# A change to a kernel

A Trainium2 kernel in raw Bass. Each change is traced through the code before it is run; then its result is given, and at the end why.

## The inputs

The reference program's inputs, by name, type and shape:

~~~text
x: float32 [16, 128, 128]
ctx_1024: float32 [16, 128, 128]
g_xattn: float32 [4]
g_ffn: float32 [4]
L0_xattn_W_proj: float32 [128, 128]
L0_xattn_b_proj: float32 [128]
L0_ffn_Wg: float32 [128, 8]
L0_ffn_W1: float32 [8, 128, 256]
L0_ffn_W2: float32 [8, 128, 256]
L0_ffn_W3: float32 [8, 256, 128]
L1_xattn_gamma_x: float32 [128]
L1_xattn_beta_x: float32 [128]
L1_xattn_gamma_l: float32 [128]
L1_xattn_beta_l: float32 [128]
L1_xattn_Wq: float32 [128, 512]
L1_xattn_Wkv: float32 [128, 1024]
L1_xattn_Wo: float32 [512, 128]
L1_ffn_router_w: float32 [16, 128]
L1_ffn_router_bias: float32 [16]
L1_ffn_up_proj: float32 [16, 128, 64]
L1_ffn_gate_proj: float32 [16, 128, 64]
L1_ffn_down_proj: float32 [16, 64, 128]
L1_ffn_sh_gate: float32 [128, 128]
L1_ffn_sh_up: float32 [128, 128]
L1_ffn_sh_down: float32 [128, 128]
L2_xattn_W_q: float32 [128, 128]
L2_xattn_b_q: float32 [128]
L2_xattn_W_k: float32 [128, 128]
L2_xattn_b_k: float32 [128]
L2_xattn_W_v: float32 [128, 128]
L2_xattn_b_v: float32 [128]
L2_xattn_W_out: float32 [128, 128]
L2_xattn_b_out: float32 [128]
L2_ffn_W_r: float32 [128, 128]
L2_ffn_W_k: float32 [128, 128]
L2_ffn_W_v: float32 [128, 128]
L2_ffn_mu_r: float32 [128]
L2_ffn_mu_k: float32 [128]
L3_xattn_Wq: float32 [128, 128]
L3_xattn_bq: float32 [128]
L3_xattn_Wk: float32 [128, 128]
L3_xattn_bk: float32 [128]
L3_xattn_Wv: float32 [128, 128]
L3_xattn_bv: float32 [128]
L3_xattn_Wo: float32 [128, 128]
L3_xattn_bo: float32 [128]
L3_ffn_Wr: float32 [8, 128]
L3_ffn_W1: float32 [8, 512, 128]
L3_ffn_b1: float32 [8, 512]
L3_ffn_W2: float32 [8, 128, 512]
L3_ffn_b2: float32 [8, 128]
~~~

## The kernel

This version passes the check below. Parts that the changes do not touch are left out, as marked.

~~~python
import concourse.bass as bass
from concourse import mybir
from contextlib import ExitStack
import numpy as np
FP32 = mybir.dt.float32
BF16 = mybir.dt.bfloat16
FP32R = mybir.dt.float32r
ALU = mybir.AluOpType
ACT = mybir.ActivationFunctionType
AX = mybir.AxisListType
B, T, D = 16, 128, 128
EPS = 1e-5
NH, DH = 16, 8
HG = 4
NG = NH // HG
L1H, L1D = 8, 64
L1P = L1H // 2
# ... lines 18 to 24 left out
CH = 256
# ... lines 26 to 49 left out
def split(ap, b):
    return ap.rearrange("p (a b) -> p a b", b=b)
def over(ap, n, axis):
    p, a = ap.shape
    return ap.unsqueeze(axis).broadcast_to([p, n, a] if axis == 1 else [p, a, n])
# ... lines 55 to 58 left out
def wait(eng, sem, value):
    if not isinstance(value, int) or value > 0:
        eng.wait_ge(sem, value)
# ... lines 62 to 65 left out
def walk(eng, stages):
    lags = [lag for _, lag in stages]
    lo, hi = max(lags) + 2, min(lags) + B
    pairs = (hi - lo) // 2
    def tick(t, parity):
        for stage, lag in stages:
            b = t - lag
            if not isinstance(b, int) or 0 <= b < B:
                stage(b, (parity + lag) % 2)
    for t in range(min(lags), lo):
        tick(t, t % 2)
    with eng.Fori(0, pairs) as i:
        for k in range(2):
            tick(i * 2 + (lo + k), (lo + k) % 2)
    for t in range(lo + 2 * pairs, max(lags) + B):
        tick(t, t % 2)
class Semaphores:
    pass
def norm_names(sems, prefix):
    s = Semaphores()
    s.raw_stats, s.stats, s.var_eps, s.rstd = sems.new(prefix, "raw_stats stats var_eps rstd")
    return s
class Sublayer:
    def __init__(self, nc, core):
        self.nc, self.core, self.held = nc, core, []
    def new(self, prefix, text):
        made = [self.nc.alloc_semaphore(f"{prefix}_{name}") for name in text.split()]
        self.held += made
        return made
# ... lines 95 to 99 left out
        self.core.used = self.held
# ... lines 101 to 105 left out
def set_up(nc, ctx, k, a):
    def sb(name, shape, dt=FP32):
        return ctx.enter_context(nc.sbuf_tensor(name, shape, dt))
# ... lines 109 to 114 left out
    k.cols_t = sb("cols", [128, width(COLS)])
    k.cols = views(k.cols_t, COLS)
    k.consts_t = sb("consts", [128, width(CONSTS)])
    k.c = views(k.consts_t, CONSTS)
    k.maskb = sb("mask_bias", [128, 128 + 4 * T], BF16)
# ... lines 120 to 129 left out
    k.half = sb("half_and_eps", [128, 2])
    k.logits = sb("logits", [128, B, E1])
    k.gate_t = sb("expert_weights", [128, B * E1])
    k.gate_w = lambda n: split(k.gate_t[:, 0:B * n], n)
    k.small = sb("small", [128, 1024])
    k.bank = ctx.enter_context(nc.psum_tensor("banks", [128, 8, 512], FP32))
def attention_scratch(nc, k, tag):
    scratch = ExitStack()
    k.e, k.pT, k.work, k.mid = (scratch.enter_context(nc.sbuf_tensor(f"{name}_{tag}", shape, FP32)) for name, shape in (
        ("exps", [128, 2, 2048]), ("probs_keymajor", [128, 2048]), ("work", [128, 8192]), ("mid", [128, 1280])))
    return scratch
def expert_scratch(nc, k, tag, gates, hidden, weights, b2):
    scratch = ExitStack()
    k.gates, k.hidden, k.wT, k.b2x, k.w_hi, k.w_lo, k.x_hi, k.x_lo = (
        scratch.enter_context(nc.sbuf_tensor(f"{name}_{tag}", [128, n], dt)) for name, n, dt in (
# ... lines 145 to 148 left out
def layer_norm_steps(nc, k, sem, st, mv, rstd):
# ... lines 150 to 154 left out
    def deviation(pool, s, n):
        wait(pool, sem.stats, n)
        nc.gpsimd.tensor_tensor(rstd[:, s, 0:1], mv[:, s, 1:2], k.half[:, 1:2], ALU.add).then_inc(sem.var_eps, 1)
        wait(pool, sem.var_eps, n)
        nc.gpsimd.tensor_tensor(rstd[:, s, 1:2], rstd[:, s, 0:1], k.half[:, 0:1], ALU.pow).then_inc(sem.rstd, 1)
    def normalise(dve, dst, src, s, n):
        wait(dve, sem.rstd, n)
        return nc.vector.tensor_scalar(dst, src, mv[:, s, 0:1], rstd[:, s, 1:2], ALU.subtract, ALU.mult)
    return statistics, deviation, normalise
def norm_scratch(tile, at_):
    st = split(tile[:, at_:at_ + 12], 6)
    mv = split(tile[:, at_ + 12:at_ + 16], 2)
    rstd = split(tile[:, at_ + 16:at_ + 20], 2)
    return st, mv, rstd
def load_block(nc, sems, k, a, ld):
    s = Semaphores()
    (s.zeroed, s.tanh, s.transposed, s.ctxT, s.ready) = sems.new("load", """
        zeroed tanh transposed ctxT ready""")
    c, rows = k.c, k.rows
    with nc.Block() as block:
# ... lines 175 to 182 left out
        def _(act):
            act.dma_start(k.rows_t[:, :], a.rows.partition_broadcast(128)).then_inc(ld.rows, 16)
            act.dma_start(k.cols_t[:, :], a.cols).then_inc(ld.rows, 16)
# ... lines 186 to 189 left out
            for half in range(2):
                act.dma_start(k.down1[64 * half:64 * half + 64, :, half * D:half * D + D],
                              a.down[half].rearrange("e h d -> h e d")).then_inc(ld.weights[3], 16)
            act.wait_ge(ld.rows, 32)
            nc.scalar.activation(k.tg[:, :], rows["gates"], ACT.Tanh).then_inc(s.tanh, 1)
            for g in range(4):
                act.wait_ge(s.transposed, g + 1)
                nc.scalar.activation(k.ctxT[:, 4 * g:4 * g + 4, :].rearrange("p a b -> p (a b)"),
                                     k.bank[:, g, :], ACT.Copy).then_inc(s.ctxT, 1)
# ... lines 199 to 214 left out
        def _(dve):
            nc.vector.memset(k.down1[:, :, :], 0.0).then_inc(s.zeroed, 1)
            nc.vector.memset(k.half[:, 0:1], -0.5).then_inc(s.zeroed, 1)
            nc.vector.memset(k.half[:, 1:2], EPS).then_inc(s.zeroed, 1)
            dve.wait_ge(s.tanh, 1)
            dve.wait_ge(ld.consts, 16)
            nc.vector.tensor_copy(k.maskb[:, 0:128], c["ident"]).then_inc(s.ready, 1)
            nc.vector.tensor_copy(split(k.maskb[:, 128:], T), over(c["window"], HG, 1)).then_inc(s.ready, 1)
            dve.wait_ge(ld.rows, 32)
            dve.wait_ge(ld.ctx, 16)
            dve.wait_ge(ld.x, 16)
            for n, (name, gate) in enumerate((("b_proj", 0), ("b_out", 2), ("b3o", 3))):
                nc.vector.tensor_scalar(k.tgb[:, n, :], rows[name], k.tg[:, gate:gate + 1], None,
                                        ALU.mult).then_inc(s.ready, 1)
            nc.vector.tensor_scalar(k.omu[:, :], k.cols_t[:, 6:8], -1.0, 1.0, ALU.mult, ALU.add).then_inc(s.ready, 1)
def small_head_attention(nc, sems, k, tag, src, masked, project, w_out, tg, tgb, w_gate, n_gate, ld):
# ... lines 231 to 245 stand in the diff
    xhT = split(w[:, 3328:3584], T)
    kT = split(w[:, 3584:3840], T)
    ctxs = split(w[:, 3840:4096], T)
    ots = w[:, 4096:4608]
    o = w[:, 4608:4736]
    oT = w[:, 4736:4864]
    xh2 = split(w[:, 4864:5120], D)
    xs2 = split(w[:, 5120:5376], T)
    vtok = w[:, 5376:5376 + B * D].rearrange("p (b d) -> p b d", b=B) if project else k.ctx
    mx = split(k.small[:, 0:2 * NH], NH)
    rc = k.small[:, 32:48]
    first = norm_scratch(k.small, 64)
    second = norm_scratch(k.small, 96)
    s1, s2 = norm_names(sems, tag + "_in"), norm_names(sems, tag + "_out")
    stats1, dev1, norm1 = layer_norm_steps(nc, k, s1, *first)
    stats2, dev2, norm2 = layer_norm_steps(nc, k, s2, *second)
    with nc.Block() as block:
        @block.sync
        def _(sp):
# ... lines 265 to 280 stand in the diff
            def output_transpose(b, sl):
                wait(pe, s.ots, b + 1)
                wait(pe, s.added, b)
                if w_gate is not None:
                    wait(pe, s.logits_out, b - 1)
                wait(pe, s.xs2, b - 1)
                for g in range(NG):
                    last = nc.tensor.transpose(bank[:, MB, g * 128:(g + 1) * 128], ots[:, g * 128:(g + 1) * 128],
                                               c["ident"])
                last.then_inc(s.otr, 1)
            def probs(first):
                def stage(b, sl):
                    wait(pe, s.exp, b + 1)
                    for g in range(first, first + 2):
                        wait(pe, s.pT, b * NG + (g - 1))
                        if g == 0:
                            wait(pe, s.ots, b)
                        for j in range(HG):
                            h = g * HG + j
# ... lines 300 to 303 left out
            def out_T(b, sl):
                wait(pe, s.o, b + 1)
                nc.tensor.transpose(bank[:, MB, 0:T], o, c["ident"]).then_inc(s.oTp, 1)
            def next_T(b, sl):
                wait(pe, s.xh2, b + 1)
# ... lines 309 to 311 left out
                wait(pe, s.xs2, b)
                nc.tensor.transpose(bank[:, MB, 256:256 + T], xh2[:, sl, :], c["ident"]).then_inc(s.xT2, 1)
            def in_T(b, sl):
                wait(pe, s.xh, b + 1)
                wait(pe, s.q, b)
                if project:
                    wait(pe, s.kT, b)
                    wait(pe, s.v, b)
                nc.tensor.transpose(bank[:, MA, 0:T], xh[:, sl, :], c["ident"]).then_inc(s.xTp, 1)
            def pv(b, sl):
                wait(pe, s.pT, b * NG + NG)
                wait(pe, s.vpad, b + 1)
                for g in range(NG):
                    for j in range(HG):
                        h = g * HG + j
                        last = nc.tensor.matmul(bank[32 * j:32 * j + 32, PT, g * T:(g + 1) * T], vpad[:, sl, h, :],
                                                k.pT[:, h * T:(h + 1) * T], start=True, stop=True)
                last.then_inc(s.pv, 1)
            def out(b, sl):
                wait(pe, s.oT, b + 1)
                nc.tensor.matmul(bank[:, MB, 128:256], oT, w_out, start=True, stop=True).then_inc(s.out, 1)
            def logits(b, sl):
                wait(pe, s.xs2, b + 1)
                nc.tensor.matmul(bank[:, MB, 384:384 + n_gate], xs2[:, sl, :], w_gate,
                                 start=True, stop=True).then_inc(s.logits, 1)
            def qkv(b, sl):
                wait(pe, s.xhT, b + 1)
                wait(pe, s.ctxs, b + 1)
                nc.tensor.matmul(bank[:, MA, 128:256], k.w["wq2"], xhT[:, sl, :], start=True, stop=True)
# ... lines 341 to 370 stand in the diff
                heads = split(bank[:, MB, :], 32)
                nc.vector.reciprocal(rc, heads[:, :, DH:DH + 1].rearrange("p h o -> p (h o)")).then_inc(s.recip, 1)
                wait(dve, s.recip, b + 1)
                wait(dve, s.oTp, b)
                nc.vector.tensor_tensor(split(o, DH), heads[:, :, 0:DH], over(rc, DH, 2), ALU.mult).then_inc(s.o, 1)
            def add(b, sl):
                wait(dve, s.out, b + 1)
                wait(dve, s.biased, b + 1)
                nc.vector.scalar_tensor_tensor(at(k.x, b), bank[:, MB, 128:256], tg, at(k.x, b), ALU.mult,
                                               ALU.add).then_inc(s.added, 1)
            def stats_in(b, sl):
                stats1(dve, at(k.x, b), sl, b + 1, s.xh)
            def norm_in(b, sl):
                wait(dve, s.xTp, b - 1)
                norm1(dve, xh[:, sl, :], at(k.x, b), sl, b + 1).then_inc(s.xh, 1)
            def stats_out(b, sl):
                wait(dve, s.added, b + 1)
                stats2(dve, at(k.x, b), sl, b + 1, s.xh2)
            def norm_out(b, sl):
                wait(dve, s.xT2, b - 1)
                norm2(dve, xh2[:, sl, :], at(k.x, b), sl, b + 1).then_inc(s.xh2, 1)
            def values(b, sl):
                wait(dve, s.qkv, b + 1)
                wait(dve, s.q, b + 1)
                nc.vector.tensor_tensor(at(vtok, b), bank[:, MA, 384:512], k.rows["b_v"], ALU.add).then_inc(s.v, 1)
            walk(dve, [(shift(1), 4), (norm_in, 1), (stats_in, 0), (maximum(0), 3), (add, 6), (shift(0), 3),
                  (values, 2), (stats_out, 6), (maximum(1), 3), (norm_out, 6), (divide, 5)]
                 if project else
                 [(shift(0), 3), (add, 6), (stats_out, 6), (maximum(1), 3), (stats_in, 0), (shift(1), 3),
# ... lines 400 to 406 stand in the diff
                if project:
                    wait_apart(pool, k, s.qkv, b - 1)
                    nc.gpsimd.tensor_copy(ctxs[:, sl, :], at(k.ctxT, b)).then_inc(s.ctxs, 1)
            def bias(b, sl):
                wait_apart(pool, k, s.xh, b + 1)
                nc.gpsimd.tensor_tensor(at(k.x, b), at(k.x, b), tgb, ALU.add).then_inc(s.biased, 1)
            def dev_out(b, sl):
                dev2(pool, sl, b + 1)
            def spread_keys(b, sl):
                if project:
                    wait(pool, s.kT, b + 1)
                wait_apart(pool, k, s.scores, b * 2 - 2)
                keys = kT[:, sl, :] if project else at(k.ctxT, b)
                nc.gpsimd.tensor_tensor(kx[:, sl, :, :], over(keys, HG, 1), over(c["headmask"], T, 2),
                                        ALU.mult).then_inc(s.keys, 1)
            def spread_values(b, sl):
                if project:
                    wait(pool, s.v, b + 1)
                wait_apart(pool, k, s.pv, b - 1)
                nc.gpsimd.tensor_copy(vpad[:, sl, :, 0:DH], split(at(vtok, b), DH)).then_inc(s.vpad, 1)
            def keep(b, sl):
                wait_apart(pool, k, s.xs2, b + 1)
                nc.gpsimd.tensor_copy(at(k.xT, b), xs2[:, sl, :]).then_inc(s.kept, 1)
            walk(pool, [(dev_in, 0), (spread_values, 3), (dev_out, 5), (spread_keys, 1), (bias, 4), (keep, 6)]
                 if project else
# ... lines 432 to 438 stand in the diff
            def probs_out(b, sl):
                for g in range(NG):
                    wait(act, s.ptr, b * NG + (g + 1))
                    if g == 0:
                        wait(act, s.pv, b)
                    nc.scalar.activation(k.pT[:, g * 512:(g + 1) * 512], bank[:, PT + g % 2, :], ACT.Copy).then_inc(s.pT, 1)
            def out_T(b, sl):
                wait(act, s.oTp, b + 1)
                wait(act, s.out, b)
                nc.scalar.activation(oT, bank[:, MB, 0:T], ACT.Copy).then_inc(s.oT, 1)
            def next_T(b, sl):
                wait(act, s.xT2, b + 1)
                wait(act, s.kept, b - 1)
                if w_gate is not None:
                    wait(act, s.logits, b - 1)
                nc.scalar.activation(xs2[:, sl, :], bank[:, MB, 256:256 + T], ACT.Copy).then_inc(s.xs2, 1)
            def in_T(b, sl):
                wait(act, s.xTp, b + 1)
                wait(act, s.qkv, b - 1)
                nc.scalar.activation(xhT[:, sl, :], bank[:, MA, 0:T], ACT.Copy).then_inc(s.xhT, 1)
            def queries(b, sl):
                if project:
                    wait(act, s.qkv, b + 1)
                    wait(act, s.keys, b - 1)
                    nc.scalar.activation(kT[:, sl, :], bank[:, MA, 256:384], ACT.Identity,
                                         bias=cols["b_k"]).then_inc(s.kT, 1)
# ... lines 465 to 478 stand in the diff
                nc.scalar.activation(ots, bank[:, PT, :], ACT.Copy).then_inc(s.ots, 1)
            def logits(b, sl):
                wait_apart(act, k, s.logits, b + 1)
                nc.scalar.activation(at(k.logits, b)[:, 0:n_gate], bank[:, MB, 384:384 + n_gate],
                                     ACT.Copy).then_inc(s.logits_out, 1)
            walk(act, [(queries, 1), (outputs, 4), (next_T, 6), (probs_out, 3), (in_T, 0), (out_T, 4), (exps, 2)]
                 if project else
                 [(outputs, 4), (logits, 6), (probs_out, 3), (queries, 0), (out_T, 4), (exps, 2), (next_T, 5)])
def latent_attention(nc, sems, k, ld):
# ... lines 488 to 499 stand in the diff
    t1, t2 = w[:, 6656:7168], w[:, 7168:7680]
    oT = w[:, 7680:8192]
    m = k.mid
    ch, xh, lh, xh2, xs2 = (split(m[:, n * 256:(n + 1) * 256], 128) for n in range(5))
    mx = split(k.small[:, 0:16], L1H)
    nmx = split(k.small[:, 16:32], L1H)
    sums = split(k.small[:, 32:48], L1H)
    inv = split(k.small[:, 48:64], L1H)
# ... lines 508 to 513 left out
    SCALE = L1D ** -0.5
    with nc.Block() as block:
# ... lines 516 to 519 left out
        def _(pe):
            def in_T(b, sl):
                wait(pe, s.ch, b + 1)
                wait(pe, s.lh, b + 1)
                wait(pe, s.v, 2 * b)
                nc.tensor.transpose(bank[:, MA, 0:T], ch[:, sl, :], c["ident"])
                nc.tensor.transpose(bank[:, MA, T:2 * T], lh[:, sl, :], c["ident"]).then_inc(s.inT, 1)
            def scores(half):
                def stage(b, sl):
                    wait(pe, s.q, b + 1)
# ... lines 530 to 538 stand in the diff
                def stage(b, sl):
                    gate(b)
                    for p in range(L1P):
                        last = nc.tensor.matmul(bank[:, MA, p * T:(p + 1) * T], k.w[weight][:, p * 128:(p + 1) * 128],
                                                kvT[:, sl, part * T:(part + 1) * T], start=True, stop=True)
                    last.then_inc(done, 1)
                return stage
            k_ctx = project("wk1", 0, s.k1, lambda b: wait(pe, s.kvT, b + 1))
            k_rot = project("wkrot1", 0, s.k2, lambda b: wait(pe, s.t1, b + 1))
            k_lat = project("wk1", 1, s.k3, lambda b: wait(pe, s.t2, b + 1))
            query = project("wq1", 1, s.q1, lambda b: wait(pe, s.k_lat, b + 1))
            def values(i):
                def stage(b, sl):
                    wait(pe, s.q, b + 1) if i == 0 else wait(pe, s.v, 2 * b + 1)
                    nc.tensor.matmul(bank[:, MA, :], kvT[:, sl, i * T:(i + 1) * T], k.w["wv1"], start=True,
                                     stop=True).then_inc(s.v1, 1)
                return stage
            def probs(g0):
                def stage(b, sl):
                    for g in range(g0, g0 + 2):
                        wait(pe, s.norm, b * L1H + 2 * g + 2)
                        wait(pe, s.pT, b * 4 + (g - 1))
                        if g == 0:
                            wait(pe, s.oT, b)
                        for j in range(4):
                            n = g * 4 + j
                            last = nc.tensor.transpose(bank[:, PT + g % 2, j * T:(j + 1) * T],
                                                       k.e[:, sl, n * T:(n + 1) * T], c["ident"])
                        last.then_inc(s.ptr, 1)
                return stage
            def pv(b, sl):
                wait(pe, s.pT, b * 4 + 4)
                wait(pe, s.v, 2 * b + 2)
                for p in range(L1P):
# ... lines 573 to 581 stand in the diff
                wait(pe, s.added, b)
                wait(pe, s.logits_out, b - 1)
                for p in range(L1P):
                    last = nc.tensor.matmul(bank[:, MB, 0:D], oT[:, p * 128:(p + 1) * 128],
                                            k.w["wo1"][:, p * D:(p + 1) * D], start=p == 0, stop=p == L1P - 1)
                last.then_inc(s.out, 1)
            def next_T(b, sl):
                wait(pe, s.xh2, b + 1)
                wait(pe, s.added, min(b + 2, B) if isinstance(b, int) else b + 2)
                wait(pe, s.logits_out, b)
                wait(pe, s.xs2, b)
                nc.tensor.transpose(bank[:, MB, 128:256], xh2[:, sl, :], c["ident"]).then_inc(s.xT2, 1)
            def logits(b, sl):
                wait(pe, s.xs2, b + 1)
                wait(pe, s.logits_out, b)
                nc.tensor.matmul(bank[:, MB, 256:256 + E1], xs2[:, sl, :], k.w["wg1"], start=True,
                                 stop=True).then_inc(s.logits, 1)
            pe.wait_ge(ld.weights[2], 16)
            walk(pe, [(k_rot, 1), (probs(2), 3), (k_lat, 1), (next_T, 5), (query, 1), (pv, 3), (values(0), 1),
                      (logits, 5), (scores(0), 1), (values(1), 1), (scores(1), 1), (in_T, 0), (out, 3), (k_ctx, 0),
                      (probs(0), 2)])
        @block.vector
        def _(dve):
            def normalise(b, sl):
                wait(dve, s.exp, L1H * b + L1H)
                nc.vector.reciprocal(inv[:, sl, :], sums[:, sl, :]).then_inc(s.inv, 1)
                wait(dve, s.inv, b + 1)
                for h in range(L1H):
                    part = k.e[:, sl, h * 256:(h + 1) * 256]
                    nc.vector.tensor_scalar(part, part, inv[:, sl, h:h + 1], None, ALU.mult).then_inc(s.norm, 1)
            def rope_cos(b, sl):
                wait(dve, s.k1, b + 1)
                wait(dve, s.k_ctx, b)
                nc.vector.tensor_tensor(split(t1, T), split(bank[:, MA, :], T), over(c["cos"], L1P, 1),
                                        ALU.mult).then_inc(s.t1, 1)
            def rope_sin(b, sl):
                wait(dve, s.k2, b + 1)
                nc.vector.tensor_tensor(split(t2, T), split(bank[:, MA, :], T), over(c["sin"], L1P, 1),
                                        ALU.mult).then_inc(s.t2, 1)
            def maximum(b, sl):
                wait(dve, s.scores, 2 * b + 2)
                wait(dve, s.exp, L1H * (b - 1))
                nc.vector.tensor_reduce(mx[:, sl, :], bank[:, 0:4, :].rearrange("p g (j t) -> p (g j) t", j=2), AX.X,
                                        ALU.max).then_inc(s.max, 1)
                wait(dve, s.max, b + 1)
                nc.vector.tensor_scalar(nmx[:, sl, :], mx[:, sl, :], -SCALE, None, ALU.mult).then_inc(s.nmax, 1)
            def values(b, sl):
                wait(dve, s.v1, 2 * b + 1)
                wait(dve, s.pv, b - 1)
                nc.vector.tensor_copy(v[:, sl, 0, :], bank[:, MA, :]).then_inc(s.v, 1)
            def add(b, sl):
                wait(dve, s.out, b + 1)
                wait(dve, s.xh, b + 1)
                nc.vector.scalar_tensor_tensor(at(k.x, b), bank[:, MB, 0:D], tg, at(k.x, b), ALU.mult,
                                               ALU.add).then_inc(s.added, 1)
            def stats_in(b, sl):
                stats_x(dve, at(k.x, b), sl, b + 1, s.xh)
                stats_c(dve, at(k.ctx, b), sl, b + 1, s.ch)
            def norm_in(b, sl):
                wait(dve, s.lh, b - 1)
                norm_x(dve, xh[:, sl, :], at(k.x, b), sl, b + 1).then_inc(s.xh, 1)
                wait(dve, s.inT, b - 1)
                norm_c(dve, ch[:, sl, :], at(k.ctx, b), sl, b + 1).then_inc(s.ch, 1)
                wait(dve, s.xh, b + 1)
                stats_l(dve, xh[:, sl, :], sl, b + 1, s.lh)
            def norm_latent(b, sl):
                wait(dve, s.inT, b - 1)
                norm_l(dve, lh[:, sl, :], xh[:, sl, :], sl, b + 1).then_inc(s.lh, 1)
            def stats_out(b, sl):
                wait(dve, s.added, b + 1)
                stats_o(dve, at(k.x, b), sl, b + 1, s.xh2)
            def norm_out(b, sl):
                wait(dve, s.xT2, b - 1)
                norm_o(dve, xh2[:, sl, :], at(k.x, b), sl, b + 1).then_inc(s.xh2, 1)
            def logits(b, sl):
                wait(dve, s.logits, b + 1)
                nc.vector.tensor_tensor(at(k.logits, b)[:, 0:E1], bank[:, MB, 256:256 + E1], k.rows["router_bias"],
                                        ALU.add).then_inc(s.logits_out, 1)
            walk(dve, [(norm_out, 6), (rope_sin, 2), (add, 5), (maximum, 3), (norm_in, 1), (stats_out, 5),
# ... lines 661 to 667 stand in the diff
            def dev_latent(b, sl):
                dev_l(pool, sl, b + 1)
            def dev_out(b, sl):
                dev_o(pool, sl, b + 1)
            def rope_add(b, sl):
                wait(pool, s.t1, b + 1)
                wait(pool, s.t2, b + 1)
                wait(pool, s.scores, 2 * (b - 1))
                nc.gpsimd.tensor_tensor(kT[:, sl, :, 0:T], split(t1, T), split(t2, T), ALU.add).then_inc(s.k_ctx, 1)
            def keep(b, sl):
                wait_apart(pool, k, s.xs2, b + 1)
                nc.gpsimd.tensor_copy(at(k.xT, b), xs2[:, sl, :]).then_inc(s.kept, 1)
# ... lines 680 to 686 stand in the diff
                for i, (gamma, beta) in enumerate((("gamma_x", "beta_x"), ("gamma_l", "beta_l"))):
                    last = nc.scalar.activation(kvT[:, sl, i * T:(i + 1) * T], bank[:, MA, i * T:(i + 1) * T], ACT.Identity,
                                                scale=cols[gamma], bias=cols[beta])
                last.then_inc(s.kvT, 1)
            def probs(g0):
                def stage(b, sl):
                    for g in range(g0, g0 + 2):
                        wait(act, s.ptr, b * 4 + (g + 1))
                        if g == 0:
                            wait(act, s.pv, b)
                        nc.scalar.activation(k.pT[:, g * 512:(g + 1) * 512], bank[:, PT + g % 2, :],
                                             ACT.Copy).then_inc(s.pT, 1)
                return stage
            def k_lat(b, sl):
                wait(act, s.k3, b + 1)
                wait(act, s.scores, 2 * (b - 1))
                nc.scalar.activation(kT[:, sl, :, T:2 * T], split(bank[:, MA, :], T), ACT.Copy).then_inc(s.k_lat, 1)
# ... lines 704 to 713 stand in the diff
                wait(act, s.inv, b - 1)
                for h in range(L1H):
                    nc.scalar.activation(k.e[:, sl, h * 256:(h + 1) * 256],
                                         bank[:, h // 2, (h % 2) * 256:(h % 2) * 256 + 256], ACT.Exp,
                                         bias=nmx[:, sl, h:h + 1], scale=SCALE,
                                         accum_out=sums[:, sl, h:h + 1]).then_inc(s.exp, 1)
            def next_T(b, sl):
                wait(act, s.xT2, b + 1)
                wait(act, s.kept, b - 1)
                wait(act, s.logits, b - 1)
                nc.scalar.activation(xs2[:, sl, :], bank[:, MB, 128:256], ACT.Copy).then_inc(s.xs2, 1)
            def outputs(b, sl):
                wait(act, s.pv, b + 1)
                wait(act, s.out, b)
                nc.scalar.activation(oT, bank[:, PT, :], ACT.Copy).then_inc(s.oT, 1)
            def values(b, sl):
                wait(act, s.v1, 2 * b + 2)
                wait(act, s.pv, b - 1)
                nc.scalar.activation(v[:, sl, 1, :], bank[:, MA, :], ACT.Copy).then_inc(s.v, 1)
            walk(act, [(exps, 2), (outputs, 3), (values, 1), (in_T, 0), (probs(0), 2), (probs(2), 2), (k_lat, 0),
                       (next_T, 4), (query, 0)])
def choose_experts(nc, s, k, n, gate, dve, act):
    lg = k.logits[:, :, 0:n]
# ... lines 737 to 741 left out
    count = k.c["countdown0" if n == E0 else "countdown1"].unsqueeze(1).broadcast_to([128, B, n])
# ... lines 743 to 752 left out
    step(v.tensor_reduce(m1, lg, AX.X, ALU.max))
    step(v.tensor_tensor(eq1, lg, over(m1, n, 2), ALU.is_equal))
    step(v.tensor_tensor(eq1, eq1, count, ALU.mult))
    step(v.tensor_reduce(r1, eq1, AX.X, ALU.max))
    step(v.tensor_tensor(eq1, eq1, over(r1, n, 2), ALU.is_equal))
    step(v.scalar_tensor_tensor(lg2, eq1, DROP, lg, ALU.mult, ALU.add))
    step(v.tensor_reduce(m2, lg2, AX.X, ALU.max))
    step(v.tensor_tensor(eq2, lg2, over(m2, n, 2), ALU.is_equal))
    step(v.tensor_tensor(eq2, eq2, count, ALU.mult))
    step(v.tensor_reduce(r2, eq2, AX.X, ALU.max))
    step(v.tensor_tensor(eq2, eq2, over(r2, n, 2), ALU.is_equal))
    step(v.tensor_tensor(d, m2, m1, ALU.subtract))
# ... lines 765 to 770 left out
    step(v.tensor_tensor(wt, eq1, over(w1, n, 2), ALU.mult))
    step(v.tensor_tensor(eq2, eq2, over(w2, n, 2), ALU.mult))
# ... lines 773 to 791 left out
def expert_layer(nc, sems, k, tag, steps, slots, func, n_gate, gate, loaded, b2=None):
    s = Semaphores()
    (s.gate_step, s.wT, s.wT_out, s.b2, s.b2_rows, s.b2_added, s.h, s.up, s.added, s.y, s.act, s.gate_exp, s.x_hi,
     s.x_lo, s.w_hi, s.w_lo) = sems.new(tag, """
# ... lines 796 to 798 left out
    first, rest = slice(0, CH), slice(CH, B * T)
    bank, n = k.bank, len(steps)
# ... lines 801 to 807 left out
    before = [sum(parts[:e]) for e in range(n)]
    hidden = lambda slot: bank[:, per * slot:per * (slot + 1), :].rearrange("p a b -> p (a b)")
    with nc.Block() as block:
# ... lines 811 to 858 left out
        def _(act):
            nc.scalar.activation(k.x_hi[:, first], xT[:, first], ACT.Copy).then_inc(s.x_hi, 1)
            act.wait_ge(loaded[0], loaded[1])
            for e in range(n):
                at_ = starts[e] * 128
                for ap in steps[e].sources:
                    last = nc.scalar.activation(k.w_hi[:, at_:at_ + ap.shape[1]], ap, ACT.Copy)
# ... lines 866 to 868 left out
            nc.scalar.activation(k.x_hi[:, rest], xT[:, rest], ACT.Copy).then_inc(s.x_hi, 1)
            def nonlinear(cc, e):
# ... lines 871 to 876 left out
                else:
                    wait(act, s.y, m + 1 - slots)
                    for i, bias in enumerate(steps[e].biases):
                        last = nc.scalar.activation(hs[e % slots][:, i * CH:(i + 1) * CH], src[:, i * CH:(i + 1) * CH],
                                                    func, bias=bias)
                    last.then_inc(s.h, 1)
                if b2 is not None and e == n // 2 + 1 and isinstance(cc, int) and cc == 0:
                    act.wait_ge(s.wT, 1)
                    nc.scalar.activation(wT, bank[:, 7, 0:T], ACT.Copy).then_inc(s.wT_out, 1)
# ... lines 886 to 919 left out
        def _(pool):
# ... lines 921 to 929 left out
            nc.gpsimd.tensor_tensor(k.x_lo[:, first], xT[:, first], k.x_hi[:, first], ALU.subtract).then_inc(s.x_lo, 1)
# ... lines 931 to 933 left out
            nc.gpsimd.tensor_tensor(k.x_lo[:, rest], xT[:, rest], k.x_hi[:, rest], ALU.subtract).then_inc(s.x_lo, 1)
# ... lines 935 to 937 left out
def receptance_layer(nc, sems, k):
    s = Semaphores()
    (s.xh, s.xs, s.xT, s.xr, s.xk, s.kr, s.rk, s.ka, s.tt, s.kv, s.cleared, s.pk, s.sg, s.pr, s.added) = sems.new("f2", """
        xh xs xT xr xk kr rk ka tt kv cleared pk sg pr added""")
    c, cols, bank, w = k.c, k.cols, k.bank, k.work
    xh = split(w[:, 0:256], D)
# ... lines 944 to 948 left out
    with nc.Block() as block:
# ... lines 950 to 953 left out
        def _(pe):
            def in_T(b, sl):
                wait(pe, s.xh, b + 1)
                wait(pe, s.xs, b - 1)
                nc.tensor.transpose(bank[:, sl, 0:T], xh[:, sl, :], c["ident"]).then_inc(s.xT, 1)
            def project(b, sl):
# ... lines 960 to 970 left out
        def _(act):
            act.wait_ge(s.cleared, 1)
            def in_T(b, sl):
# ... lines 974 to 977 left out
                nc.scalar.activation(xs[:, sl, 1:T + 1], bank[:, sl, 0:T], ACT.Copy).then_inc(s.xs, 1)
# ... lines 979 to 986 left out
        def _(pool):
            nc.gpsimd.memset(xs, 0.0).then_inc(s.cleared, 1)
            pool.wait_ge(s.cleared, 1)
# ... lines 990 to 997 left out
        def _(dve):
            def stats_in(b, sl):
                stats(dve, at(k.x, b), sl, b + 1, s.xh)
            def norm_in(b, sl):
                wait(dve, s.xT, b - 1)
                norm(dve, xh[:, sl, :], at(k.x, b), sl, b + 1).then_inc(s.xh, 1)
# ... lines 1004 to 1021 left out
            def add(b, sl):
                wait(dve, s.tt, b + 1)
                wait(dve, s.xh, b + 1)
# ... lines 1025 to 1027 left out
def correlation_block(nc, sems, k, scratch_g, scratch_c):
    s = Semaphores()
    (s.xh, s.xhT, s.xT, s.ctxs, s.qk_out, s.v, s.qkv, s.g2, s.g, s.skew, s.mean, s.m, s.all_mean, s.eq,
     s.eqT, s.eqT_out, s.rank, s.cw, s.cwT, s.cwT_out, s.cr, s.pen, s.ex, s.biased, s.sent0, s.sent1,
     s.cr2, s.sent_c, s.circ, s.step) = sems.new("c3", """
        xh xhT xT ctxs qk_out v qkv g2 g skew mean m all_mean eq eqT eqT_out rank cw cwT cwT_out cr pen
        ex biased sent0 sent1 cr2 sent_c circ step""")
    c, cols, bank, w = k.c, k.cols, k.bank, k.work
    xh, xhT, qT, kT, ctxs = (split(w[:, 256 * n:256 * (n + 1)], 128) for n in range(5))
# ... lines 1037 to 1047 left out
    with nc.Block() as block:
        @block.tensor
        def _(pe):
            def in_T(b, sl):
                wait(pe, s.xh, b + 1)
                wait(pe, s.xhT, b - 1)
                nc.tensor.transpose(bank[:, sl, 0:T], xh[:, sl, :], c["ident"]).then_inc(s.xT, 1)
            def project(b, sl):
                wait(pe, s.xhT, b + 1)
                wait(pe, s.ctxs, b + 1)
# ... lines 1058 to 1061 left out
                nc.tensor.matmul(bank[:, 2 + sl, 256:384], ctxs[:, sl, :], k.w["wv3"], start=True, stop=True).then_inc(s.qkv, 1)
            def products(b, sl):
                wait(pe, s.qk_out, b + 1)
                wait(pe, s.g2, b - 1)
                nc.tensor.matmul(bank[:, 4 + sl, 0:T], kT[:, sl, :], qT[:, sl, :], start=True, stop=True).then_inc(s.g, 1)
# ... lines 1067 to 1077 left out
            nc.tensor.matmul(bank[0:B, 7, 256:256 + T], eqT, c["earlier"], start=True, stop=True).then_inc(s.rank, 1)
# ... lines 1079 to 1083 left out
        def _(act):
            def in_T(b, sl):
                wait(act, s.xT, b + 1)
                wait(act, s.qkv, b - 1)
                nc.scalar.activation(xhT[:, sl, :], bank[:, sl, 0:T], ACT.Copy).then_inc(s.xhT, 1)
            def qk(b, sl):
                wait(act, s.qkv, b + 1)
                wait(act, s.g, b - 1)
                nc.scalar.activation(qT[:, sl, :], bank[:, 2 + sl, 0:T], ACT.Identity, bias=cols["b3q"])
                nc.scalar.activation(kT[:, sl, :], bank[:, 2 + sl, T:2 * T], ACT.Identity, bias=cols["b3k"]).then_inc(s.qk_out, 1)
# ... lines 1094 to 1097 left out
        def _(pool):
# ... lines 1099 to 1101 left out
            pool.wait_ge(s.xh, B)
            nc.gpsimd.tensor_tensor(k.x[:, :, :], k.x[:, :, :], over(k.tgb[:, 2, :], B, 1), ALU.add).then_inc(s.biased, 1)
# ... lines 1104 to 1121 left out
        def _(dve):
            def stats_in(b, sl):
                stats(dve, at(k.x, b), sl, b + 1, s.xh)
            def norm_in(b, sl):
                wait(dve, s.xT, b - 1)
                norm(dve, xh[:, sl, :], at(k.x, b), sl, b + 1).then_inc(s.xh, 1)
            def context(b, sl):
                wait(dve, s.qkv, b - 1)
                nc.vector.tensor_copy(ctxs[:, sl, :], at(k.ctxT, b)).then_inc(s.ctxs, 1)
            def values(b, sl):
                wait(dve, s.qkv, b + 1)
                wait(dve, s.qk_out, b + 1)
                nc.vector.tensor_tensor(at(vtok, b), bank[:, 2 + sl, 256:384], k.rows["b3v"], ALU.add).then_inc(s.v, 1)
            def twice(b, sl):
                wait(dve, s.g, b + 1)
                wait(dve, (s.sent0, s.sent1)[sl], 8 * (b - sl))
                nc.vector.tensor_copy(g2[:, sl, :, :], over(bank[:, 4 + sl, 0:T], 2, 1)).then_inc(s.g2, 1)
# ... lines 1139 to 1163 left out
            v.tensor_reduce(mxv[:, 0:1], tmp, AX.X, ALU.max).then_inc(s.pen, 1)
            dve.wait_ge(s.pen, 1)
            v.tensor_scalar(tmp, tmp, mxv[:, 0:1], None, ALU.subtract).then_inc(s.pen, 1)
# ... lines 1167 to 1172 left out
            v.tensor_copy(cr2, over(bank[0:B, 6, 256:256 + T], 2, 1)).then_inc(s.cr2, 1)
def roll_block(nc, sems, k):
    s = Semaphores()
    (s.xs2, s.vs, s.vm, s.agg_out, s.agg, s.added, s.out, s.xh2, s.xT2, s.logits_out, s.logits) = sems.new("r3", """
        xs2 vs vm agg_out agg added out xh2 xT2 logits_out logits""")
    c, bank, w = k.c, k.bank, k.work
    vtok = w[:, 2048:4096].rearrange("p (b d) -> p b d", b=B)
    circ = k.pT[:, :].rearrange("p (b t) -> p b t", b=B)
    vs, agg, xh2, xs2 = (split(w[:, 256 * n:256 * (n + 1)], 128) for n in range(4))
# ... lines 1182 to 1184 left out
    with nc.Block() as block:
# ... lines 1186 to 1194 left out
        def _(pe):
# ... lines 1196 to 1206 left out
            def next_T(b, sl):
                wait(pe, s.xh2, b + 1)
                wait(pe, s.xs2, b - 1)
                nc.tensor.transpose(bank[:, 4 + sl, 0:T], xh2[:, sl, :], c["ident"]).then_inc(s.xT2, 1)
            def logits(b, sl):
                wait(pe, s.xs2, b + 1)
                wait(pe, s.logits_out, b)
                nc.tensor.matmul(bank[:, 6, 0:E3], xs2[:, sl, :], k.w["wg3"], start=True, stop=True).then_inc(s.logits, 1)
            walk(pe, [(mirror, 0), (next_T, 5), (logits, 6), (out, 1), (aggregate, 0)])
        @block.scalar
        def _(act):
            def mirrored(b, sl):
                wait(act, s.vm, b + 1)
                wait(act, s.agg, b - 1)
                nc.scalar.activation(vs[:, sl, :], bank[:, 7, 0:D], ACT.Copy).then_inc(s.vs, 1)
            def aggregated(b, sl):
                wait(act, s.agg, b + 1)
                wait(act, s.out, b - 1)
                nc.scalar.activation(agg[:, sl, :], bank[:, sl, 0:T], ACT.Copy).then_inc(s.agg_out, 1)
            def next_T(b, sl):
                wait(act, s.xT2, b + 1)
                wait(act, s.logits, b - 1)
                nc.scalar.activation(xs2[:, sl, :], bank[:, 4 + sl, 0:T], ACT.Copy)
                nc.scalar.activation(at(k.xT, b), bank[:, 4 + sl, 0:T], ACT.Copy).then_inc(s.xs2, 1)
            def logits(b, sl):
                wait_apart(act, k, s.logits, b + 1)
                nc.scalar.activation(at(k.logits, b)[:, 0:E3], bank[:, 6, 0:E3], ACT.Copy).then_inc(s.logits_out, 1)
            walk(act, [(mirrored, 0), (next_T, 5), (logits, 6), (aggregated, 0)])
        @block.vector
        def _(dve):
# ... lines 1237 to 1243 left out
            def norm_out(b, sl):
                wait(dve, s.xT2, b - 1)
                norm(dve, xh2[:, sl, :], at(k.x, b), sl, b + 1).then_inc(s.xh2, 1)
            walk(dve, [(norm_out, 3), (add, 0), (stats_out, 1)])
def flamingo_layers(nc, a, out, until=8):
    ctx = ExitStack()
    with ctx:
# ... lines 1251 to 1275 left out
        if until >= 3:
            with attention_scratch(nc, k, "a1"), Sublayer(nc, k) as sems:
# ... lines 1278 to 1315 left out
    return np.ascontiguousarray(np.concatenate(arrays, axis=1))
# ... lines 1317 to 1331 left out
def kernel(**inputs):
# ... lines 1333 to 1353 left out
    cols = [i[n].reshape(128, 1) for n in ("L1_xattn_gamma_x", "L1_xattn_beta_x", "L1_xattn_gamma_l", "L1_xattn_beta_l",
# ... lines 1355 to 1370 left out
    a.x, a.ctx, a.rows, a.cols, a.consts, a.down, a.b2_3 = (
        dram[name] for name in ("x", "ctx", "rows", "cols", "consts", "down", "b2_3"))
# ... lines 1373 to 1377 left out
~~~

## The check

Each version is built for the chip and then run in the instruction-level simulator with its race detector on. The run must end, and the outputs must be finite and agree with the reference within bounds. A version can fail by a data race, a semaphore race, a deadlock, NaN or inf, wrong values, a read of memory that it has not written, or a refusal by the build. The simulator fills memory that was never written with NaN and refuses most reads of bytes that still belong to an earlier tile.

## Change 1, to the kernel above

~~~diff
--- before.py
+++ after.py
@@ -231,15 +231,14 @@
     s = Semaphores()
     (s.q, s.keys, s.shifted, s.scores, s.ots, s.added, s.logits_out, s.xs2, s.otr, s.exp, s.pT, s.ptr,
      s.o, s.oTp, s.xh2, s.xT2, s.xh, s.kT, s.v, s.xTp, s.vpad, s.pv, s.oT, s.out, s.logits, s.xhT,
-     s.ctxs, s.qkv, s.max, s.recip, s.biased, s.cleared, s.padded, s.kept) = sems.new(tag, """
+     s.ctxs, s.qkv, s.max, s.recip, s.biased, s.padded, s.kept) = sems.new(tag, """
         q keys shifted scores ots added logits_out xs2 otr exp pT ptr o oTp xh2 xT2 xh kT v xTp vpad pv
-        oT out logits xhT ctxs qkv max recip biased cleared padded
-        kept""")
+        oT out logits xhT ctxs qkv max recip biased padded kept""")
     c, cols = k.c, k.cols
     bank = k.bank
     MA, MB, PT = 6, 7, 4
     w = k.work
-    qz = w[:, 0:1024].rearrange("p (s g t) -> p s g t", s=2, g=NG)
+    qT = split(w[:, 0:256], T)
     kx = w[:, 1024:2048].rearrange("p (s j t) -> p s j t", s=2, j=HG)
     vpad = w[:, 2048:3072].rearrange("p (s h c) -> p s h c", s=2, h=NH)
     xh = split(w[:, 3072:3328], D)
@@ -265,16 +264,19 @@
             sems.clear_last(sp)
         @block.tensor
         def _(pe):
-            def scores(first):
+            def scores(half):
+                cols_ = slice(256 * half, 256 * half + 256)
                 def stage(b, sl):
                     wait(pe, s.q, b + 1)
                     wait(pe, s.keys, b + 1)
-                    wait(pe, s.shifted, b * 2 + (first // 2 - 1))
-                    for g in range(first, first + 2):
-                        if masked:
-                            nc.tensor.matmul(bank[:, g, :], k.maskb[:, 0:128], k.maskb[:, 128:], start=True, stop=False)
-                        last = nc.tensor.matmul(bank[:, g, :], qz[:, sl, g, :],
-                                                kx[:, sl, :, :].rearrange("p j t -> p (j t)"),
+                    wait(pe, s.shifted, b * 2 + (half - 1))
+                    if masked:
+                        for g in range(NG):
+                            nc.tensor.matmul(bank[:, g, cols_], k.maskb[:, 0:128], k.maskb[:, 128:384], start=True, stop=False)
+                    for g in range(NG):
+                        rows_ = slice(32 * g, 32 * g + 32)
+                        last = nc.tensor.matmul(bank[:, g, cols_], qT[rows_, sl, :],
+                                                kx[rows_, sl, 2 * half:2 * half + 2, :].rearrange("p j t -> p (j t)"),
                                                 start=not masked, stop=True)
                     last.then_inc(s.scores, 1)
                 return stage
@@ -341,30 +343,33 @@
                 nc.tensor.matmul(bank[:, MA, 256:384], k.w["wk2"], ctxs[:, sl, :], start=True, stop=True)
                 nc.tensor.matmul(bank[:, MA, 384:512], ctxs[:, sl, :], k.w["wv2"], start=True, stop=True).then_inc(s.qkv, 1)
             pe.wait_ge(ld.weights[4 if project else 0], 16)
-            walk(pe, [(out_T, 5), (scores(0), 2), (qkv, 1), (out, 5), (pv, 4), (scores(2), 2), (next_T, 6),
+            walk(pe, [(out_T, 5), (scores(0), 2), (qkv, 1), (out, 5), (pv, 4), (scores(1), 2), (next_T, 6),
                   (probs(0), 3), (output_transpose, 4), (probs(2), 3), (in_T, 0)]
                  if project else
                  [(scores(0), 1), (logits, 6), (probs(0), 3), (output_transpose, 4), (in_T, 0), (probs(2), 3),
-                  (out_T, 4), (scores(2), 1), (out, 4), (pv, 3), (next_T, 5)])
+                  (out_T, 4), (scores(1), 1), (out, 4), (pv, 3), (next_T, 5)])
         @block.vector
         def _(dve):
             nc.vector.memset(vpad, 0.0).then_inc(s.padded, 1)
             dve.wait_ge(s.padded, 1)
             nc.vector.memset(vpad[:, :, :, DH:DH + 1], 1.0).then_inc(s.padded, 1)
+            def half_scores(half):
+                return bank[:, 0:NG, 256 * half:256 * half + 256].rearrange("p g (j t) -> p g j t", j=2)
+            def half_max(sl, half):
+                return mx[:, sl, 8 * half:8 * half + 8].rearrange("p (g j) -> p g j", j=2)
             def maximum(half):
                 def stage(b, sl):
                     wait(dve, s.scores, b * 2 + (half + 1))
-                    nc.vector.tensor_reduce(mx[:, sl, 8 * half:8 * half + 8],
-                                            bank[:, 2 * half:2 * half + 2, :].rearrange("p g (j t) -> p (g j) t", j=HG),
-                                            AX.X, ALU.max).then_inc(s.max, 1)
+                    nc.vector.tensor_reduce(half_max(sl, half), half_scores(half), AX.X, ALU.max).then_inc(s.max, 1)
                 return stage
             def shift(half):
                 def stage(b, sl):
                     wait(dve, s.max, b * 2 + (half + 1))
                     wait(dve, s.ptr, b * NG - NG)
-                    nc.vector.tensor_tensor(split(k.e[:, sl, 1024 * half:1024 * half + 1024], T),
-                                            bank[:, 2 * half:2 * half + 2, :].rearrange("p g (j t) -> p (g j) t", j=HG),
-                                            over(mx[:, sl, 8 * half:8 * half + 8], T, 2), ALU.subtract).then_inc(s.shifted, 1)
+                    to = k.e[:, sl, :].rearrange("p (g j t) -> p g j t", g=NG, j=HG)[:, :, 2 * half:2 * half + 2, :]
+                    nc.vector.tensor_tensor(to, half_scores(half),
+                                            half_max(sl, half).unsqueeze(3).broadcast_to([128, NG, 2, T]),
+                                            ALU.subtract).then_inc(s.shifted, 1)
                 return stage
             def divide(b, sl):
                 wait(dve, s.otr, b + 1)
@@ -400,7 +405,6 @@
                   (divide, 5), (norm_out, 6), (maximum(0), 2), (norm_in, 0)])
         @block.gpsimd
         def _(pool):
-            nc.gpsimd.memset(qz, 0.0).then_inc(s.cleared, 1)
             pool.wait_ge(s.padded, 2)
             def dev_in(b, sl):
                 dev1(pool, sl, b + 1)
@@ -432,7 +436,6 @@
                  [(dev_in, 0), (spread_keys, 0), (dev_out, 5), (keep, 6), (bias, 0), (spread_values, 3)])
         @block.scalar
         def _(act):
-            act.wait_ge(s.cleared, 1)
             def exps(b, sl):
                 wait(act, s.shifted, b * 2 + 2)
                 nc.scalar.activation(k.e[:, sl, :], k.e[:, sl, :], ACT.Exp, scale=float(1 / np.sqrt(DH))).then_inc(s.exp, 1)
@@ -465,14 +468,10 @@
                 else:
                     wait(act, s.xTp, b + 1)
                 wait(act, s.scores, b * 2 - 2)
-                for g in range(NG):
-                    p = slice(32 * g, 32 * g + 32)
-                    if project:
-                        last = nc.scalar.activation(qz[p, sl, g, :], bank[p, MA, 128:256], ACT.Identity,
-                                                    bias=cols["b_q"][p, :])
-                    else:
-                        last = nc.scalar.activation(qz[p, sl, g, :], bank[p, MA, 0:T], ACT.Copy)
-                last.then_inc(s.q, 1)
+                if project:
+                    nc.scalar.activation(qT[:, sl, :], bank[:, MA, 128:256], ACT.Identity, bias=cols["b_q"]).then_inc(s.q, 1)
+                else:
+                    nc.scalar.activation(qT[:, sl, :], bank[:, MA, 0:T], ACT.Copy).then_inc(s.q, 1)
             def outputs(b, sl):
                 wait(act, s.pv, b + 1)
                 wait(act, s.otr, b)
@@ -488,12 +487,12 @@
     s = Semaphores()
     (s.ch, s.lh, s.v, s.inT, s.q, s.k_ctx, s.k_lat, s.exp, s.scores, s.k1, s.kvT, s.k2, s.t1, s.k3, s.t2,
      s.q1, s.v1, s.norm, s.pT, s.oT, s.ptr, s.pv, s.added, s.logits_out, s.out, s.xh2, s.xs2, s.xT2,
-     s.logits, s.inv, s.max, s.nmax, s.xh, s.cleared, s.kept) = sems.new("a1", """
+     s.logits, s.inv, s.max, s.nmax, s.xh, s.kept) = sems.new("a1", """
         ch lh v inT q k_ctx k_lat exp scores k1 kvT k2 t1 k3 t2 q1 v1 norm pT oT ptr pv added logits_out
-        out xh2 xs2 xT2 logits inv max nmax xh cleared kept""")
+        out xh2 xs2 xT2 logits inv max nmax xh kept""")
     c, cols, bank, w = k.c, k.cols, k.bank, k.work
     MA, MB, PT = 6, 7, 4
-    qm = w[:, 0:2048].rearrange("p (s h t) -> p s h t", s=2, h=L1H)
+    qT = w[:, 0:1024].rearrange("p (s h t) -> p s h t", s=2, h=L1P)
     kT = w[:, 2048:4096].rearrange("p (s h t) -> p s h t", s=2, h=L1P)
     v = w[:, 4096:6144].rearrange("p (s i n) -> p s i n", s=2, i=2)
     kvT = w[:, 6144:6656].rearrange("p (s t) -> p s t", s=2)
@@ -530,9 +529,11 @@
                     wait(pe, s.k_ctx, b + 1)
                     wait(pe, s.k_lat, b + 1)
                     wait(pe, s.exp, L1H * b - (L1H // 2 if half == 0 else 0))
-                    for h in range(4 * half, 4 * half + 4):
-                        last = nc.tensor.matmul(bank[:, h // 2, (h % 2) * 256:(h % 2) * 256 + 256], qm[:, sl, h, :],
-                                                kT[:, sl, h // 2, :], start=True, stop=True)
+                    for p in range(2 * half, 2 * half + 2):
+                        for par in range(2):
+                            rows_ = slice(64 * par, 64 * par + 64)
+                            last = nc.tensor.matmul(bank[:, 2 * half + par, (p % 2) * 256:(p % 2) * 256 + 256],
+                                                    qT[rows_, sl, p, :], kT[rows_, sl, p, :], start=True, stop=True)
                     last.then_inc(s.scores, 1)
                 return stage
             def project(weight, part, done, gate):
@@ -573,9 +574,10 @@
                     for i in range(2):
                         for par in range(2):
                             h = 2 * p + par
+                            n = 4 * (p // 2) + 2 * par + p % 2
                             last = nc.tensor.matmul(bank[64 * par:64 * par + 64, PT, p * T:(p + 1) * T],
                                                     v[:, sl, i, h * L1D:(h + 1) * L1D],
-                                                    k.pT[:, (2 * h + i) * T:(2 * h + i + 1) * T], start=i == 0, stop=i == 1)
+                                                    k.pT[:, (2 * n + i) * T:(2 * n + i + 1) * T], start=i == 0, stop=i == 1)
                 last.then_inc(s.pv, 1)
             def out(b, sl):
                 wait(pe, s.oT, b + 1)
@@ -661,7 +663,6 @@
                        (values, 2), (logits, 6), (norm_latent, 1), (normalise, 3), (stats_in, 0), (rope_cos, 1)])
         @block.gpsimd
         def _(pool):
-            nc.gpsimd.memset(qm, 0.0).then_inc(s.cleared, 1)
             def dev_in(b, sl):
                 dev_x(pool, sl, b + 1)
                 dev_c(pool, sl, b + 1)
@@ -680,7 +681,6 @@
             walk(pool, [(rope_add, 1), (keep, 6), (dev_in, 0), (dev_out, 4), (dev_latent, 0)])
         @block.scalar
         def _(act):
-            act.wait_ge(s.cleared, 1)
             def in_T(b, sl):
                 wait(act, s.inT, b + 1)
                 wait(act, s.v1, 2 * (b - 1))
@@ -704,10 +704,7 @@
             def query(b, sl):
                 wait(act, s.q1, b + 1)
                 wait(act, s.scores, 2 * (b - 1))
-                for par in range(2):
-                    p = slice(64 * par, 64 * par + 64)
-                    last = nc.scalar.activation(qm[p, sl, par::2, :], split(bank[p, MA, :], T), ACT.Copy)
-                last.then_inc(s.q, 1)
+                nc.scalar.activation(qT[:, sl, :, :], split(bank[:, MA, :], T), ACT.Copy).then_inc(s.q, 1)
             def exps(b, sl):
                 wait(act, s.nmax, b + 1)
                 wait(act, s.ptr, 4 * (b - 1))
~~~

### Trace

1. The diff, hunk by hunk.
 - Small-head semaphores: `cleared` leaves; `qz` (1024 columns of `work`) becomes `qT = split(w[:, 0:256], T)`.
 - PE `scores(half)`: from banks 2·half and 2·half+1 at full width to banks 0–3 at columns `cols_`, using 32-row operands; the masks are halved to `k.maskb[:, 128:384]`.
 - PE walks: `scores(2)` is renamed `scores(1)`, with the same places and lags.
 - DVE: `half_scores`, `half_max`, `maximum` and `shift` use the new column halves of banks 0–3; `mx` gets a new order.
 - Pool and ACT: the memset of `qz` and the wait on `s.cleared` go.
 - ACT `queries`: one full-height copy into `qT`.
 - Latent layer: `qm` becomes `qT` (1024 columns), `cleared` goes, scores use 64-row operands and banks `2 * half + par`, `pv` indexes probabilities by `n`, and `query` is one copy.

2. Does the removal of `cleared` leave anything unwritten? The memset only supplied the zeros of the padded queries. Now `nc.scalar.activation(qT[:, sl, :], ...).then_inc(s.q, 1)` writes all 128 partitions of the slot, and PE holds `wait(pe, s.q, b + 1)`. For b=0 the wait is 1, for b=7 it is 8, for b=15 it is 16. Rewriting slot b%2 waits `s.scores, b * 2 - 2`, which covers both halves of b-2. The slot is written before it is read and is not overwritten early; closed.

3. Small-head arithmetic. Does the contraction over 32 rows keep the heads? `kx` is keys times `headmask`, spread over j=0..3; rows 32g..32g+31 are group g, formerly the only nonzero rows of `qz[:, sl, g, :]`. Half 0 takes j=0,1 and half 1 takes j=2,3, into columns j·128 of bank g: the old cell for head 4g+j. The mask block is the window repeated HG times, so its first 256 columns serve either half. `half_max` places the maximum at 8·half+2g+j, and `shift` reads the same view. `to` selects g and j in the old layout of `k.e`, so probabilities keep their places.

4. Do the four row tiles meet in a bank? The Trainium skill's PSUM page says that different row tiles may not access one bank at once. Tile g writes only bank g, and the masks run on the full array first. The mask's start clears the written bits of a whole bank, including the other half's columns, but that half's sums are already complete, and data is not cleared. No fault between PE writes shows here.

5. Now the readers of those banks. Does the wait in `scores` still separate PE from DVE? The line is `wait(pe, s.shifted, b * 2 + (half - 1))`. For half 0 it asks 2b-1, for half 1 it asks 2b. `shift(0)` of b-1 makes the count 2b-1 and `shift(1)` of b-1 makes it 2b. These are the old numbers, where half 0 meant banks 0–1 and half 1 banks 2–3. Both halves now lie in banks 0–3 on all partitions.

6. Trip b=0. `scores(0)` writes banks 0–3, columns 0:256, and raises `s.scores` to 1. DVE `maximum(0)` waits for `b * 2 + (half + 1)` = 1 and reads `bank[:, 0:NG, 0:256]`. PE's `scores(1)` for b=0 waits for `s.shifted` ≥ 0, which `wait` skips, and writes banks 0–3, columns 256:512. No wait in that stage names `s.max` or a shift of b=0. Can the stages between on PE order it? In the non-projecting walk, tick 1 has `scores(0)` of 0, `in_T` of 1, then `scores(1)` of 0. `in_T` of 1 waits for `s.xh` = 2, from `norm_in` on DVE in tick 1. DVE's `maximum(0)` has lag 2, so b=0 stands in tick 2, after that `norm_in`. It may therefore begin while `scores(1)` of 0 is writing.

7. Middle trip b=7, same walk. `scores(1)` of 7 asks `s.shifted` ≥ 14, met by `shift(1)` of 6, which DVE issues in tick 9. `maximum(0)` of 7 is issued later in the same tick 9 and needs only `s.scores` ≥ 15, from `scores(0)` of 7. So after `shift(1)` of 6, PE writing the upper columns and DVE reading the lower columns of banks 0–3 are both released, and neither waits for the other.

8. The other crossing. `scores(0)` of 8 asks `s.shifted` ≥ 15, met once `shift(0)` of 7 is done. DVE then still has `maximum(1)` and `shift(1)` of 7, both reading banks 0–3 at columns 256:512. PE may write columns 0:256 of those banks meanwhile. For the last pair, `scores(0)` of 15 asks 29, and `shift(1)` of 14 is the 30th. Before the change these were disjoint banks.

9. Are disjoint columns enough? The Trainium skill's PSUM page says no: a TensorE write and a VectorE read in one bank and quadrant collide even at disjoint columns, and hardware does not arbitrate. The rest of the kernel guards whole banks: DVE `values` waits for `s.q` before reading other columns of MA than ACT reads, and latent `next_T` waits for `s.added` and `s.logits_out` before writing other columns of MB. The crossings of steps 6 to 8 have no such wait.

10. The projecting walk: `scores(0)` and `scores(1)` both have lag 2 on PE, with `qkv`, `out` and `pv` between. `qkv` waits for `s.xhT` and `s.ctxs`, `out` for `s.oT`, `pv` for `s.pT` and `s.vpad`. None names the maximum of the current b. The direct wait is again `s.shifted` ≥ 2b, so the crossing is present there too.

11. Latent layer. For half 0, p=0,1 and par=0,1 write banks 0,1; half 1 writes banks 2,3. Each 64-row tile keeps its own bank within a half. Head 2p+par lands in slot n = 4(p//2)+2par+p%2: head 1 (p=0, par=1) in slot 2, head 2 (p=1, par=0) in slot 1. `exps` and `normalise` run by slot, and `pv` uses the same n with the head's value columns. The wait `L1H * b - 4` for half 0 covers slots 0–3 of b-1, which are banks 0,1. `query` fills `qT` on all rows after `s.scores` 2(b-1). This part closes.

12. Weighing. Values and head order agree in both sublayers, and no changed wait forms a cycle. The fault is the column split inside `small_head_attention`: PE writes one half of banks 0–3 while DVE is free to read the other half, with no semaphore between. It recurs in every block element from b=0. The forecast is a PSUM bank conflict reported as a data race.

Verdict before the run: it fails with a data race (chance of passing: 5 in 100).

### Result

The version failed with a data race.

~~~text
PsumBankConflict: PSUM bank conflict (core 0): DVE READ(banks) and the earlier PE WRITE(banks) both use PSUM bank 0, partitions 0-31, and nothing orders them: the earlier instruction is PE instruction #27 and engine DVE is only synchronized with PE instructions through #25.
Prior Instruction I-166 :  PE Matmult wait:S[a0_keys]>=1 out=[dt.float32@banks_set+256:[[4096, 128], [1, 256]]] in=[dt.bfloat16@mask_bias_set+128:[[640, 128], [1, 256]], dt.bfloat16@mask_bias_set:[[640, 128], [1, 128]]] start_tensor_calc=True stop_tensor_calc=False tile_size=(128, 128) tile_position=(0, 0) 
Current Instruction I-1059 : DVE TensorReduce wait:S[a0_scores]>=1 out=[dt.float32@small_set:[[1024, 128], [1, 8]]] in=[dt.float32@banks_set:[[4096, 128], [512, 4], [128, 2], [1, 128]]] op=AluOpType.max axis=AxisListType.X  update:S[a0_max]++1
~~~

## Trying a fix

Step 6 found it: PE instruction #27 is the first mask matmul of `scores(1)` for b=0, columns 256:512 of bank 0 (`banks_set+256`). The DVE TensorReduce is `maximum(0)`, waiting `a0_scores` ≥ 1, which covers PE only through #25.

~~~diff
--- before.py
+++ after.py
@@ -270,5 +270,5 @@
                     wait(pe, s.q, b + 1)
                     wait(pe, s.keys, b + 1)
-                    wait(pe, s.shifted, b * 2 + (half - 1))
+                    wait(pe, s.shifted, b * 2 + half)
                     if masked:
                         for g in range(NG):
~~~

Half 1 now waits for `shift(0)` of b, half 0 for `shift(1)` of b-1, so every read of banks 0-3 ends before the next write. Both DVE walks raise `s.shifted` in that order. The new risk is a deadlock: what DVE needs before `shift(0)` of b stands ahead of `scores(1)` of b in both PE walks. Left-out lines leave some doubt; passing is likely. Chance of passing: 90 in 100.

The patched version passed the check.

The run confirms that one wait, moved one count up, ends the conflict without a deadlock, in the simulator; the patched version was not run on a chip. It cures the fault: each half's reads end before PE writes the other half. Given up is the overlap of those writes with DVE reads of banks 0–3. The whole column split and row tiles stay. No other printed place needs the mend: the latent halves keep separate banks.

## Why change 1 failed

The deciding rule, in the Trainium skill's PSUM page and in the message alike, is that a PE write and a VectorE read must not meet in one bank and quadrant. The page measured disjoint columns too: error `PSUM_COLLISION`, mostly wrong data for the reader. Before the change each half owned two whole banks, and the same `s.shifted` counts guarded them. A run on a chip would meet this error whenever the two overlap in time; no chip run is shown.

The trace in hindsight. The forecast was right. Steps 6 and 9 decided it: `scores(1)` of b=0 unguarded against `maximum(0)`, and disjoint columns no defence.

Step 10 asserts the same crossing in the projecting walk; the message names only semaphores of `a0`, so the projecting sublayer is not shown by this run. Steps 3, 4 and 11 closed the 32-row and 64-row tiles, the column order and the latent reorder. The patched version keeps all of these and alters one wait, and it passed, which supports those closings in the simulator.

To carry over. When work that two engines share in PSUM moves from whole banks to columns of shared banks, recheck every wait by bank and quadrant: unchanged counts that guarded separate banks may no longer keep the two engines apart.
